# A change to a kernel

A Trainium2 kernel in raw Bass. Each change is traced through the code before it is run; then its result is given, and at the end why.

## The inputs

The reference program's inputs, by name, type and shape:

~~~text
L0_attn_hidden_states: float32 [1, 2048, 512]
L0_attn_w_in: float32 [1284, 512]
L0_attn_conv_w: float32 [768, 4]
L0_attn_conv_b: float32 [768]
L0_attn_A_log: float32 [4]
L0_attn_D: float32 [4]
L0_attn_dt_bias: float32 [4]
L0_attn_w_out: float32 [512, 512]
L0_attn_ln1_w: float32 [512]
L0_attn_ln2_w: float32 [512]
L0_attn_gate_w: float32 [1792, 512]
L0_attn_up_w: float32 [1792, 512]
L0_attn_down_w: float32 [512, 1792]
L0_ffn_qweight: int32 [512, 512]
L0_ffn_scales: float32 [512, 8]
L0_ffn_zeros: float32 [512, 8]
L0_ffn_lora_A: float32 [16, 512]
L0_ffn_lora_B: float32 [512, 16]
L0_ffn_bias: float32 [512]
~~~

## The kernel

This version passes the check below. Parts that the changes do not touch are left out, as marked.

~~~python
import itertools
from contextlib import ExitStack
import concourse.bass as bass
from concourse import mybir
ALU = mybir.AluOpType
ACT = mybir.ActivationFunctionType
F32 = mybir.dt.float32
F16 = mybir.dt.float16
BF16 = mybir.dt.bfloat16
I32 = mybir.dt.int32
AX_X = mybir.AxisListType.X
P = 128
# ... lines 13 to 20 left out
N_WARM = 9
# ... lines 22 to 24 left out
def build(nc, x_in, w_in_t, conv_w, conv_b, a_log, d_skip, dt_bias, w_out_t, ln1_w, ln2_w,
          gate_t, up_t, down_t, q_t, scales_t, zeros_t, lora_a, lora_b_t, bias, out):
    T, DM = x_in.shape
    KB = DM // P
    NPROJ = w_in_t.shape[1]
    H = a_log.shape[1]
    DI = w_out_t.shape[0]
    CONV = conv_w.shape[0]
    CB = CONV // P
    NTAP = conv_w.shape[1]
    ZB = DI // P
    INTER = gate_t.shape[1]
    RANK = lora_a.shape[0]
    ST = 512
    NS = T // ST
    CH = ST // P
    NCH = T // P
    PAIR = 2 * P
# ... lines 43 to 47 left out
    with ctx:
        def sb(name, shape, dt=F32):
            return ctx.enter_context(nc.sbuf_tensor(name, shape, dt))
        def sem(name):
            return ctx.enter_context(nc.semaphore(name))
        w_ffn = [sb(f"w_ffn{p}", [P, KB, DM], F16) for p in range(2)]
        w_in = [sb(f"w_in{p}", [P, KB, NPROJ], F16) for p in range(2)]
        w_out = sb("w_out", [P, H, DM])
        raw_gu = sb("raw_gu", [P, 2, KB, PAIR])
        raw_d = sb("raw_d", [P, 2, DM])
        xs = sb("xs", [P, NCH, DM])
        h2 = sb("h2", [P, 2, KB, T], F16)
        h2T = [h2[:, p, :, :] for p in range(2)]
# ... lines 61 to 73 left out
        x_t = sb("x_t", [P, CH, DM])
        x_half = x_t[:, :, :].rearrange("p j n -> p (j n)").bitcast(F16)
        w_gu = [x_half[:, 2048 * p:2048 * (p + 1)].rearrange("p (g k n) -> p g k n", g=2, k=KB) for p in range(2)]
        n0 = sb("n0", [P, DM])
        hn = sb("hn", [P, DM])
        h2n = sb("h2n", [P, DM])
        n1 = sb("n1", [P, DM])
        n0_p, hn_p, h2n_p = (sb(name, [P, 2, DM], F16) for name in ("n0_p", "hn_p", "h2n_p"))
        x2 = sb("x2", [P, 2, DM])
        junk = sb("junk", [P, DM], BF16)
        pre = sb("pre", [P, 2, ST + NTAP - 1])
        hist = sb("hist", [P, CB, NTAP - 1])
# ... lines 86 to 91 left out
        state = sb("state", [P, H, P])
        early = h2[:, :, :, :].rearrange("p a k t -> p (a k) t").bitcast(F32)
        q_raw = early.bitcast(I32)[:, 0:KB, DM:2 * DM]
# ... lines 95 to 101 stand in the diff
        cT = [cT_all[:, 1024 * s:1024 * (s + 1)].rearrange("p (a k t) -> p a k t", a=2, k=KB) for s in range(NC)]
        o_t = [x_t[:, s, :] for s in range(NC)]
        c_n = [n0[:, :], hn[:, :], h2n[:, :], n1[:, :]]
        c_np = [n0_p[:, :, :], hn_p[:, :, :], h2n_p[:, :, :],
# ... lines 106 to 115 left out
        hb = sb("hb", [P, DM])
        cw = sb("cw", [P, CB, NTAP])
        cb = sb("cb", [P, CB])
        al = sb("al", [P, H])
        dsk = sb("dsk", [P, H])
        dtb = sb("dtb", [P, H])
        ln1 = sb("ln1", [P, KB])
        ln2 = sb("ln2", [P, KB])
# ... lines 124 to 131 left out
        sw = sb("sw", [P, 2])
# ... lines 133 to 152 left out
        NT = CH * H
        dt = sb("dt", [P, 2, NT])
        dA = sb("dA", [P, 3, 2 * NT])
# ... lines 156 to 161 left out
        B_P = (0, 1, 2)
        B_TA, B_TB, B_G, B_CS, B_YT, B_SS = range(2, 8)
        W_IN_PIECES = (slice(DI, DI + 2 * P), slice(DI + 2 * P, NPROJ), slice(0, DI))
        W_BANKS = ((4, 5), (6, 7))
# ... lines 166 to 169 left out
        DT_AT, COL_AT, ROW_AT = 2 * P, 2 * P + 32, 3 * P
        ORDERS = ((0, 1, 2, 4, 5, 3, 6, 7), tuple(range(2 * NS)))
# ... lines 172 to 177 stand in the diff
            return PS[:, b, :].rearrange("p (h q) -> p h q", h=H)
        def chunk_of(t, c):
            return t[:, bass.ds(c, 1), :].rearrange("p o n -> p (o n)")
        def tokens_of(t, c):
            return t[:, :, :, bass.ds(c * P, P)]
        s_x = [sem(f"s_x{j}") for j in range(CH)]
# ... lines 184 to 194 stand in the diff
        e_n0T, e_ffn, e_x1, e_x1_bn, e_x1_var, e_rms1, e_hn_scale = (
            sem(n) for n in "e_n0T e_ffn e_x1 e_x1_bn e_x1_var e_rms1 e_hn_scale".split())
        e_hn_hi, e_hn_lo, e_proj, e_conv, e_hist = (
            sem(n) for n in "e_hn_hi e_hn_lo e_proj e_conv e_hist".split())
        e_tapx, e_taps, e_tanh, e_xbc, e_tanh_z, e_sz, e_dt_mm, e_spx = (
            sem(n) for n in "e_tapx e_taps e_tanh e_xbc e_tanh_z e_sz e_dt_mm e_spx".split())
        e_sp_neg, e_sp_exp, e_dA, e_cs_col, e_xB_tr, e_xB_T, e_cs, e_masked = (
            sem(n) for n in "e_sp_neg e_sp_exp e_dA e_cs_col e_xB_tr e_xB_T e_cs e_masked".split())
        e_Ld, e_wv, e_ecs, e_G, e_S, e_SD, e_cs_cut, e_cs_b = (
            sem(n) for n in "e_Ld e_wv e_ecs e_G e_S e_SD e_cs_cut e_cs_b".split())
        e_Cdec, e_xds, e_Y, e_y, e_dstate, e_state, e_n1, e_wo = (
            sem(n) for n in "e_Cdec e_xds e_Y e_y e_dstate e_state e_n1 e_wo".split())
        e_x2, e_ssq, e_ms, e_rms2, e_h2_hi, e_h2_lo = (
            sem(n) for n in "e_x2 e_ssq e_ms e_rms2 e_h2_hi e_h2_lo".split())
        e_h2T, e_xres, e_ncs, e_gu, e_tanh_g, e_silu_g, e_gated, e_gated_hi = (
            sem(n) for n in "e_h2T e_xres e_ncs e_gu e_tanh_g e_silu_g e_gated e_gated_hi".split())
        e_gated_lo, e_down, e_acc, e_w_gu0, e_w_gu1d, e_w_hi, e_fold, e_wmax = (
            sem(n) for n in "e_gated_lo e_down e_acc e_w_gu0 e_w_gu1d e_w_hi e_fold e_wmax".split())
        e_wmax_all, e_scx, e_wscale, e_dsx, e_descale, e_c_var, e_c_rstd, e_c_scale = (
            sem(n) for n in "e_wmax_all e_scx e_wscale e_dsx e_descale e_c_var e_c_rstd e_c_scale".split())
        e_cn_hi, e_cn_lo, e_cffn, e_c_bias, e_out, e_c_bn = (
            sem(n) for n in "e_cn_hi e_cn_lo e_cffn e_c_bias e_out e_c_bn".split())
        PLAN = {}
        freed = {B_P[0]: (e_x1, 3), B_P[1]: (e_x1, 4), B_P[2]: (e_n0T, 4)}
        turn = itertools.cycle((B_P[2], B_P[0], B_P[1]))
# ... lines 220 to 229 left out
        for c in range(NCH):
# ... lines 231 to 235 left out
            else:
                put(("gu", j, 0), (e_gated, j + 1), B_P[0])
                put(("gu", j, 1), (e_gated, j + 1), B_P[1])
            put(("w", c), (e_x2, c + 1), None if i + 1 < NS else B_P[2])
# ... lines 240 to 246 left out
        def _(sp_):
            def load_x(c, j):
# ... lines 249 to 266 stand in the diff
                cols = bass.ds(p * PAIR, PAIR)
                sp_.dma_start(raw_gu[:, 0, :, :], gate_v[:, :, cols]).then_inc(s_raw, 16)
                sp_.dma_start(raw_gu[:, 1, :, :], up_v[:, :, cols]).then_inc(s_raw, 16)
                sp_.dma_start(raw_d[:, :, :], down_t[cols, :].rearrange("(b p) n -> p b n", p=P)).then_inc(s_raw, 16)
            def across(dst, src, done):
                out_ = dst.rearrange("p a k t -> p (a k) t")
                sp_.dma_start_transpose(out_, src.rearrange("p a n -> p (a n)")).then_inc(done, 16)
            def t0(c):
                sp_.wait_ge(e_n0_lo, c - CH + 1)
                sp_.wait_ge(e_ffn, c - 1)
# ... lines 277 to 283 stand in the diff
                across(tokens_of(h2, c), h2n_p[:, :, :], s_h2T)
            def next_x(c):
                if c + CH < NCH:
                    sp_.wait_ge(e_x1, c + 1)
                    load_x(c + CH, c % CH)
# ... lines 289 to 309 left out
            for p in range(1, NP):
                sp_.wait_ge(e_w_gu1d, p * 2)
                load_pair(p)
            def c_t(c):
                sp_.wait_ge(e_cn_lo, c + 1)
                if c >= NC:
                    sp_.wait_ge(e_cffn, c - NC + 1)
                across(cT[c % NC], c_np[c % NC], s_cT[c % NC])
            for c in range(NC):
                c_t(c)
            for c in range(NCH):
                if c + NC < NCH:
                    c_t(c + NC)
                sp_.wait_ge(e_out, c + 1)
                sp_.dma_start(out[bass.ds(c * P, P), :], o_t[c % NC]).then_inc(s_o[c % NC], 16)
            for k in range(NC):
                sp_.wait_ge(s_o[k], 16 * (NCH // NC))
        @block.gpsimd
        def _(po):
            n_self = [0]
            def chain(ins):
                n_self[0] += 1
                ins.then_inc(e_pool, 1)
                po.wait_ge(e_pool, n_self[0])
            def rsqrt(dst, src):
                return po.tensor_tensor(dst, src, mhalf[:, 0:src.shape[-1]], ALU.pow)
            def shift(dst, r, mean):
                return po.tensor_scalar(dst, r, mean, -1.0, ALU.mult, ALU.mult)
# ... lines 338 to 342 left out
            def xb(c, j):
                po.wait_ge(e_n0_hi, c + 1)
                po.tensor_tensor(x_t[:, j, :], x_t[:, j, :], hb[:, :], ALU.add).then_inc(e_x_bias, 1)
# ... lines 346 to 350 left out
            def scan_c(c, j):
                cols = slice(j * P, (j + 1) * P)
# ... lines 353 to 355 left out
                po.tensor_tensor(xbc[s][:, 2:CB, cols], xbc[s][:, 2:CB, cols], ecs[:, j % 2, :, :], ALU.mult).then_inc(e_Cdec, 1)
# ... lines 357 to 359 left out
            def rms2(c, j):
                po.wait_ge(e_ssq, c + 1)
                po.tensor_scalar(ms[:, c:c + 1], ssq[:, c:c + 1], DOWN / DM, EPS * DOWN, ALU.mult, ALU.add).then_inc(e_ms, 1)
# ... lines 363 to 365 left out
                po.tensor_tensor(chunk_of(xs, c), chunk_of(xs, c), x2[:, j % 2, :], ALU.add).then_inc(e_xres, 1)
            def pair_max(p):
# ... lines 368 to 373 stand in the diff
            chain(po.affine_select(out=rows, in_=rows, compare_op=ALU.is_ge, fill=0.0,
                                   base=GROUP - 1, pattern=[[-P, KB], [-1, P]], channel_multiplier=GROUP))
            po.sem_inc(e_sel, 1)
            chain(po.memset(mhalf[:, :], -0.5))
            chain(po.memset(ident[:, :], 0.0))
            chain(po.affine_select(out=ident[:, :], in_=ident[:, :], compare_op=ALU.not_equal, fill=1.0,
                                   base=0, pattern=[[-1, P]], channel_multiplier=1))
            po.sem_inc(e_id, 1)
            ln0(0, 0)
            chain(po.memset(tri[:, :], 1.0))
            chain(po.affine_select(out=tri[:, :], in_=tri[:, :], compare_op=ALU.is_ge, fill=0.0,
                                   base=0, pattern=[[1, P]], channel_multiplier=-1))
            ln0(1, 1)
            po.wait_ge(s_hb, 16)
            chain(po.tensor_scalar(hb[:, :], hb[:, :], 0.5, None, ALU.mult))
# ... lines 389 to 395 left out
            chain(po.memset(cs_r[:, :], 0.0))
            chain(po.affine_select(out=cs_r[:, :], in_=cs_r[:, :], compare_op=ALU.is_ge, fill=MASKED,
                                   base=0, pattern=[[1, P]], channel_multiplier=-1))
            ln1_chain(1, 1)
            chain(po.tensor_copy(mask_b[:, :], cs_r[:, :]))
            chain(po.tensor_copy(ident_b[:, :], ident[:, :]))
            chain(po.memset(sel_f[:, :], 0.0))
            for n in range(3):
                chain(po.affine_select(out=sel_f[:, :], in_=sel_f[:, :], compare_op=ALU.not_equal, fill=1.0,
                                       base=-2 * NT * n, pattern=[[-1, NT]], channel_multiplier=1))
            ln1_chain(2, 2)
            chain(po.tensor_copy(sel_b[:, :], sel_f[:, :]))
            po.sem_inc(e_const, 1)
            ln1_chain(3, 3)
            po.wait_ge(s_small, 16 * 5)
            for h in range(H):
                chain(po.tensor_scalar(d_diag[:, h, :], ident[:, :], dsk[:, h:h + 1], None, ALU.mult))
# ... lines 413 to 452 left out
            def c_bias(c):
                po.wait_ge(e_cn_hi, c + 1)
                po.tensor_tensor(chunk_of(xs, c), chunk_of(xs, c), hb[:, :], ALU.add).then_inc(e_c_bias, 1)
# ... lines 456 to 462 left out
        def _(ac):
            def hi0(c, j):
# ... lines 465 to 470 stand in the diff
                    last = ac.activation(dst, x_t[:, j, :], ACT.Identity, scale=r0[:, c:c + 1], bias=b0[:, c:c + 1])
                last.then_inc(e_n0_hi, 1)
            def tc0(c):
                ac.wait_ge(e_n0_tr, c + 1)
                if c - 1 > 0:
                    ac.wait_ge(e_ffn, c - 1)
# ... lines 477 to 485 stand in the diff
                ac.wait_ge(e_rms2, c + 1)
                if c > 0:
                    ac.wait_ge(s_h2T, c * 16)
                ac.activation(h2n_p[:, 0, :], x2[:, j % 2, :], ACT.Copy, scale=r2[:, c:c + 1]).then_inc(e_h2_hi, 1)
            def renorm(c):
                if c > 0:
                    ac.wait_ge(e_x2, c)
                ac.activation(n1[:, :], chunk_of(xs, c), ACT.Identity, scale=r1[:, c, 0:1], bias=b1[:, c, 0:1]).then_inc(e_n1, 1)
# ... lines 494 to 496 left out
            def scan1(c, j):
# ... lines 498 to 501 left out
                ac.activation(tm[:, s, :, :], PS[:, B_TB, 0:2 * P].rearrange("p (a t) -> p a t", a=2), ACT.Copy).then_inc(e_xB_T, 1)
# ... lines 503 to 507 left out
            def scan_decay(c, j):
# ... lines 509 to 513 left out
                for h in range(H):
                    last = ac.activation(Ld[:, h, :], heads(B_CS)[:, h, :], ACT.Exp, bias=ncs[:, s, j * H + h:j * H + h + 1])
                last.then_inc(e_Ld, 1)
            def scan2(c, j):
                s = j % 2
                ac.wait_ge(e_wv, c + 1)
                for h in range(H):
                    last = ac.activation(xds[:, s, h, :], tm[:, s, 0, :], ACT.Copy, scale=wv[:, s, h:h + 1])
                last.then_inc(e_xds, 1)
            def hi_gu(x):
                for g in range(2):
                    last = ac.activation(w_gu[0][:, g, :, x * P:(x + 1) * P], raw_gu[:, g, :, x * P:(x + 1) * P], ACT.Copy, scale=sw3[:, g:g + 1])
# ... lines 526 to 531 left out
            def conv(i, b):
# ... lines 533 to 544 left out
                ac.activation(hist[:, b, :], pre[:, w, ST:], ACT.Copy).then_inc(e_hist, 1)
# ... lines 546 to 550 left out
            def tanh_z(i, h):
# ... lines 552 to 554 left out
                ac.activation(th[:, 1, :], bank(PLAN["proj", i, CB + h][0]), ACT.Tanh, scale=d_ih[:, :]).then_inc(e_tanh_z, 1)
# ... lines 556 to 566 left out
            def w_in_hi(piece):
                for k in range(KB):
                    last = ac.activation(w_in[0][:, k, piece], raw_in[:, k, piece], ACT.Copy, scale=lsw[:, k:k + 1])
                last.then_inc(e_whi, 1)
# ... lines 571 to 610 left out
            def prologue():
                hi0(4, 0)
                conv(0, 0)
                hi0(5, 1)
# ... lines 615 to 619 left out
                hi1(4, 0)
                hi0(6, 2)
# ... lines 622 to 625 left out
                hi1(5, 1)
                hi0(7, 3)
# ... lines 628 to 631 left out
                hi1(6, 2)
                hi0(8, 0)
# ... lines 634 to 637 left out
                hi1(7, 3)
                tanh_z(0, 3)
                scan_decay(0, 0)
                scan2(0, 0)
# ... lines 642 to 655 stand in the diff
            tc0(0)
# ... lines 657 to 678 stand in the diff
                if p > 0:
                    ac.wait_ge(e_gu, p * (2 * NS))
                    ac.wait_ge(e_down, p * (NS * CH))
                hi_gu(1)
                ac.activation(w_dn[0], raw_d[:, :, :], ACT.Copy, scale=sw3[:, 2:3]).then_inc(e_w_hi, 1)
            def gate(p, n):
# ... lines 685 to 688 left out
                ac.activation(gt[:, n % 2, :], bank(gu_bank(p, n, 0)), ACT.Tanh, scale=dgh[:, :]).then_inc(e_tanh_g, 1)
                ac.wait_ge(e_gated, s + 1)
                if k >= NS:
# ... lines 692 to 695 left out
                    dst = mB[0][:, i % 2, :]
                else:
                    dst = mA[0][:, k, :]
                ac.activation(dst, gp[:, n % 2, :], ACT.Copy).then_inc(e_gated_hi, 1)
# ... lines 700 to 712 left out
            def c_hi(c, k):
# ... lines 714 to 716 left out
                for dst in (c_n[k], c_np[k][:, 0, :]):
                    last = ac.activation(dst, chunk_of(xs, c), ACT.Identity, scale=rC[:, c:c + 1], bias=bC[:, c:c + 1])
# ... lines 719 to 722 left out
        def _(ve):
            n_self = [0]
            def chain(ins):
                n_self[0] += 1
                ins.then_inc(e_dve, 1)
                ve.wait_ge(e_dve, n_self[0])
            def link(ins, s, count):
# ... lines 730 to 739 stand in the diff
                link_(ve.tensor_scalar(sw_.bitcast(I32), pw_.bitcast(I32), 0x7F800000, None, ALU.bitwise_xor))
                link_(ve.tensor_scalar(sw_, sw_, 2.0 ** (W_TOP - 1), None, ALU.mult))
# ... lines 742 to 749 left out
            def prep0(c, j):
                ve.wait_ge(s_x[j], (c * 1 + (CH - j)) * (16 // CH))
# ... lines 752 to 758 stand in the diff
                ve.wait_ge(s_q[k], 16)
                ve.wait_ge(e_parts, k + 1)
                chain(ve.scalar_tensor_tensor(wf[:, k, :], bank(s_), LORA_SCALE, q_raw[:, k, :], ALU.mult, ALU.mult))
                ve.scalar_tensor_tensor(wf[:, k, :], bank(z), LORA_SCALE, wf[:, k, :], ALU.mult, ALU.add).then_inc(e_wf, 1)
            def ffn_max():
                ve.wait_ge(e_wf, KB)
                for k in range(KB):
                    chain(ve.tensor_reduce(mxf[:, k:k + 1], wf[:, k, :], AX_X, ALU.max, apply_absolute_value=True))
                ve.tensor_reduce(mx[:, 0:1], mxf[:, :], AX_X, ALU.max).then_inc(e_max, 1)
            def max_row(n):
                ve.wait_ge(e_maxT, n + 1)
                ve.tensor_reduce(mx1[:, n:n + 1], PS[0:1, B_MAX, MAX_AT[n]:MAX_AT[n] + P], AX_X, ALU.max).then_inc(e_max1, 1)
            def max_all(n):
                ve.wait_ge(e_all, n + 1)
                chain(ve.tensor_copy(mxa[:, n:n + 1], PS[:, B_MAX, MAX_AT[n] + P:MAX_AT[n] + P + 1]))
            def ffn_scale():
                max_all(0)
                power_of_two(pw[:, 0:1], sw[:, 0:1], mxa[:, 0:1], chain)
                ve.sem_inc(e_scale, 1)
# ... lines 778 to 786 stand in the diff
                chain(ve.tensor_tensor(mxk[:, :], mxk[:, :], ln1[:, :], ALU.mult))
                ve.tensor_reduce(mx[:, 1:2], mxk[:, :], AX_X, ALU.max, apply_absolute_value=True).then_inc(e_max, 1)
            def w_in_scale():
                max_all(1)
                power_of_two(pw[:, 1:2], sw[:, 1:2], mxa[:, 1:2], chain)
                chain(ve.tensor_scalar(lsw[:, :], ln1[:, :], sw[:, 1:2], None, ALU.mult))
                ve.sem_inc(e_scale, 1)
            def small_scales():
                chain(ve.tensor_scalar(d_i[:, :], pw[:, 1:2], 2.0 ** -W_TOP / ACT_SCALE, None, ALU.mult))
                chain(ve.tensor_scalar(d_ih[:, :], d_i[:, :], 0.5, None, ALU.mult))
                ve.wait_ge(s_small, 16 * 5)
                chain(ve.tensor_scalar(cw[:, :, :], cw[:, :, :], d_ih[:, :], None, ALU.mult))
                chain(ve.tensor_scalar(cb[:, :], cb[:, :], 0.5, None, ALU.mult))
                ve.wait_ge(e_aexp, 1)
# ... lines 801 to 807 stand in the diff
                                                   ALU.mult, ALU.subtract)
                last.then_inc(e_wlo, 1)
            def lo(pair_, src):
                return ve.tensor_tensor(pair_[:, 1, :], src, pair_[:, 0, :], ALU.subtract)
            def lo0(c, j):
                ve.wait_ge(e_n0_hi, c + 1)
# ... lines 814 to 820 stand in the diff
                                        ALU.mult, ALU.subtract).then_inc(e_h2_lo, 1)
            def x1_stats(c, j, b):
                ve.wait_ge(e_ffn, c + 1)
                ve.wait_ge(e_x_bias, c + 1)
                link(ve.scalar_tensor_tensor(chunk_of(xs, c), bank(b), 0.5 / ACT_SCALE if c < CH else d_f[:, :], x_t[:, j, :], ALU.mult, ALU.add),
                     e_x1, c + 1)
                stats(chunk_of(xs, c), mv1[:, c, :], st6[:, 1, :], e_x1_bn, c * 2, e_x1_var)
            def cut_decay(i, k):
# ... lines 829 to 834 left out
                elif k == 1:
                    ve.wait_ge(e_cs_cut, base + 1)
                    ve.tensor_tensor(cs_r[0:3 * NT, :], rows[0:3 * NT], cs_b[0:3 * NT, :], ALU.subtract).then_inc(e_cs_cut, 1)
                elif k == 2:
                    ve.wait_ge(e_cs_cut, base + 2)
                    ve.tensor_copy(cs_b[0:3 * NT, :], cs_r[0:3 * NT, :]).then_inc(e_cs_cut, 1)
                else:
                    ve.wait_ge(e_cs_cut, base + 3)
                    ve.tensor_tensor(cs_b[0:NT, :], cs_r[0:NT, :], cs_b[0:NT, :], ALU.subtract).then_inc(e_cs_b, 1)
# ... lines 844 to 857 left out
            def gated(c, j):
                cols = slice(j * P, (j + 1) * P)
# ... lines 860 to 872 left out
            def residual2(c, j):
# ... lines 874 to 877 left out
                ve.tensor_tensor(x2[:, j % 2, :], n1[:, :], bank(PLAN["w", c][0]), ALU.add).then_inc(e_x2, 1)
            def taps(i, b, beside=None):
# ... lines 880 to 882 left out
                for k in range(NTAP - 1):
                    if k > 0:
                        ve.wait_ge(e_tapx, base + k)
                    ins = ve.scalar_tensor_tensor(xbc[i % 2][:, b, :], pre[:, w, k:k + ST], cw[:, b, k:k + 1], xbc[i % 2][:, b, :],
# ... lines 887 to 893 left out
            def silu_z(i, h):
                ve.wait_ge(e_tanh_z, i * ZB + (h + 1))
                ve.scalar_tensor_tensor(szs[i % 2][:, h, :], th[:, 1, :], 1.0, bank(PLAN["proj", i, CB + h][0]), ALU.add, ALU.mult).then_inc(e_sz, 1)
# ... lines 897 to 916 left out
            def lo_gu(x):
                cols = slice(x * P, (x + 1) * P)
# ... lines 919 to 925 left out
            def cut_b(p):
                ve.wait_ge(e_w_hi, p * 2 + 2)
                lo_gu(1).then_inc(e_w_gu1d, 1)
                ve.scalar_tensor_tensor(w_dn[1].rearrange("p b n -> p (b n)"), raw_d[:, :, :].rearrange("p b n -> p (b n)"), sw3[:, 2:3],
                                        w_dn[0].rearrange("p b n -> p (b n)"), ALU.mult, ALU.subtract).then_inc(e_w_gu1d, 1)
            def softplus(i, k):
                base = i * N_SP
                v, m, u, s1, s2, q = (sp[:, n, :] for n in range(6))
                def rep(t):
                    return t[:, :].unsqueeze(1).broadcast_to([P, CH, H])
                def four(t):
                    return t.rearrange("p (c h) -> p c h", c=CH)
                if k == 0:
                    ve.wait_ge(e_dt_mm, i + 1)
                    ve.scalar_tensor_tensor(four(v), four(PS[:, B_TB, DT_AT:DT_AT + NT]), d_i[:, :], rep(dtb), ALU.mult, ALU.add).then_inc(e_spx, 1)
                elif k == 1:
                    ve.wait_ge(e_spx, base + 1)
                    ve.tensor_scalar(m, v, -1.0, None, ALU.mult).then_inc(e_spx, 1)
                elif k == 2:
                    ve.wait_ge(e_spx, base + 2)
                    ve.tensor_tensor(m, m, v, ALU.min).then_inc(e_sp_neg, 1)
                elif k == 3:
                    ve.wait_ge(e_sp_exp, i + 1)
                    ve.tensor_scalar(s1, u, 2.0, None, ALU.add).then_inc(e_spx, 1)
                elif k == 4:
                    ve.wait_ge(e_spx, base + 3)
                    ve.reciprocal(s2, s1).then_inc(e_spx, 1)
                elif k == 5:
                    ve.wait_ge(e_spx, base + 4)
                    ve.tensor_tensor(s1, u, s2, ALU.mult).then_inc(e_spx, 1)
                elif k == 6:
                    ve.wait_ge(e_spx, base + 5)
                    ve.tensor_tensor(s2, s1, s1, ALU.mult).then_inc(e_spx, 1)
                elif k == 7:
                    ve.wait_ge(e_spx, base + 6)
                    ve.tensor_scalar(q, s2, 1.0 / 15, None, ALU.mult).then_inc(e_spx, 1)
                elif k < 14:
                    ve.wait_ge(e_spx, base + (k - 1))
                    ve.scalar_tensor_tensor(q, q, 1.0 / (13 - 2 * (k - 8)), s2, ALU.add, ALU.mult).then_inc(e_spx, 1)
                elif k == 14:
                    ve.wait_ge(e_spx, base + 13)
                    ve.scalar_tensor_tensor(q, q, 1.0, s1, ALU.add, ALU.mult).then_inc(e_spx, 1)
                elif k == 15:
                    ve.tensor_scalar(v, v, 0.0, None, ALU.max).then_inc(e_spx, 1)
                elif k == 16:
                    ve.wait_ge(e_spx, base + 15)
                    ve.scalar_tensor_tensor(dt[:, i % 2, :], q, 2.0, v, ALU.mult, ALU.add).then_inc(e_spx, 1)
                else:
                    ve.wait_ge(e_spx, base + N_SP)
                    ve.tensor_tensor(dA[:, :, 0:NT], *(t.unsqueeze(1).broadcast_to([P, 3, NT]) for t in (dt[:, i % 2, :], a_all[:, :])),
                                     ALU.mult).then_inc(e_dA, 1)
# ... lines 977 to 984 left out
            def prologue():
# ... lines 986 to 1002 left out
                x1_stats(5, 1, PLAN["f", 5][0])
                prep0(7, 3)
# ... lines 1005 to 1009 left out
                softplus(0, 15)
                softplus(0, 16)
                softplus(0, 17)
                silu(0, 4)
                x1_stats(6, 2, PLAN["f", 6][0])
                prep0(8, 0)
# ... lines 1016 to 1025 left out
                x1_stats(7, 3, PLAN["f", 7][0])
                prep0(9, 1)
# ... lines 1028 to 1031 left out
            def step(c):
# ... lines 1033 to 1035 left out
                if c > 0:
                    i_late = (c - 1) // CH + 1
                    if i_late < NS:
# ... lines 1039 to 1050 stand in the diff
                    slot_b(i_late, q)
                if a + 1 < NCH:
                    lo0(a + 1, (a + 1) % CH)
# ... lines 1054 to 1065 left out
                if a + 2 < NCH:
                    prep0(a + 2, (a + 2) % CH)
# ... lines 1068 to 1080 left out
                if i + 1 < NS:
                    slot_a(i + 1, SLOTS[j][0], {1: 9}.get(j))
                    if j == 0:
                        softplus(i + 1, 0)
                        softplus(i + 1, 1)
                        softplus(i + 1, 2)
# ... lines 1087 to 1094 left out
                    gate_lo(0, j)
            prep0(0, 0)
            zero_rows()
# ... lines 1098 to 1105 stand in the diff
            x1_stats(0, 0, B_P[0])
            max_row(0)
# ... lines 1108 to 1124 stand in the diff
            def descale(p):
                back = 2.0 ** -W_TOP / ACT_SCALE
                ve.tensor_scalar(dgh[:, :], pw3[:, 0:1], 0.5 * back, None, ALU.mult)
                link(ve.tensor_scalar(d_tmp[:, :], pw3[:, 0:1], pw3[:, 1:2], pw3[:, 2:3], ALU.mult, ALU.mult), e_dsx, p + 1)
                ve.tensor_scalar(d_d[:, :], d_tmp[:, :], 0.5 * back * back / GATED_SCALE * 2.0 ** -W_TOP, None, ALU.mult).then_inc(e_descale, 1)
            def gate_up(p, n):
# ... lines 1131 to 1133 left out
                link(ve.scalar_tensor_tensor(gt[:, w, :], gt[:, w, :], 1.0, bank(gu_bank(p, n, 0)), ALU.add, ALU.mult), e_silu_g, s + 1)
                ve.scalar_tensor_tensor(gp[:, w, :], gt[:, w, :], GATED_SCALE, bank(gu_bank(p, n, 1)), ALU.mult, ALU.mult).then_inc(e_gated, 1)
            def gate_lo(p, n):
# ... lines 1137 to 1139 left out
                ve.tensor_tensor(lo_, gp[:, n % 2, :], hi, ALU.subtract).then_inc(e_gated_lo, 1)
# ... lines 1141 to 1144 left out
            def down(p, i):
                for t in range(CH):
                    ve.wait_ge(e_down, p * (NS * CH) + (i * CH + t + 1))
                    c = i * CH + t
                    ve.scalar_tensor_tensor(xs[:, c, :], bank(4 + t), d_d[:, :], xs[:, c, :], ALU.mult, ALU.add).then_inc(e_acc, 1)
# ... lines 1150 to 1180 left out
            def c_lo(c, k):
                ve.wait_ge(e_cn_hi, c + 1)
                lo(c_np[k], c_n[k]).then_inc(e_cn_lo, 1)
            def c_out(c, k):
# ... lines 1185 to 1188 left out
                ve.scalar_tensor_tensor(o_t[k], bank(k), d_f[:, :], chunk_of(xs, c), ALU.mult, ALU.add).then_inc(e_out, 1)
# ... lines 1190 to 1204 left out
        def _(pe):
# ... lines 1206 to 1210 left out
            def ffn_parts(k):
                s_, z = W_BANKS[k % 2]
# ... lines 1213 to 1224 stand in the diff
            def proj(i, q):
                b, freed = PLAN["proj", i, q]
# ... lines 1227 to 1242 stand in the diff
                        last = product(PS[:, B_TB, DT_AT + j * H:DT_AT + (j + 1) * H],
                                       lambda a, b, k: h2T[a][:, k, (i * CH + j) * P:(i * CH + j + 1) * P],
                                       lambda a, b, k: w_in[b][:, k, NPROJ - H:NPROJ], KB)
                    last.then_inc(e_dt_mm, 1)
            def csm(i):
                pe.wait_ge(e_dA, i + 1)
                if i > 0:
                    pe.wait_ge(e_xB_T, (i - 1) * CH + 4)
                pe.matmul(PS[:, B_TB, COL_AT:COL_AT + NT], tri[:, :], dA[:, 0, 0:NT], start=True, stop=True)
                pe.matmul(PS[0:K_CS, B_TB, ROW_AT:ROW_AT + P], dA[:, :, :].rearrange("p r n -> p (r n)")[:, 0:K_CS], tri[:, :],
                          start=True, stop=True).then_inc(e_cs_col, 1)
            def s1(c):
                i, j = divmod(c, CH)
                cols = slice(j * P, (j + 1) * P)
# ... lines 1257 to 1267 left out
                for n in range(2):
                    last = pe.transpose(PS[:, B_TB, n * P:(n + 1) * P], xbc[i % 2][:, n, cols], ident[:, :])
                last.then_inc(e_xB_tr, 1)
            def decay_rows(b, j, alone):
                for h in range(H):
                    n = j * H + h
                    last = pe.matmul(heads(b)[:, h, :], sel_b[0:K_CS, n:n + 1].broadcast_to([K_CS, P]), cs_b[0:K_CS, :],
                                     start=alone, stop=alone or h == H - 1)
                return last
            def s1_mask(c):
                pe.wait_ge(e_ecs, c + 1)
                pe.matmul(heads(B_CS), ident_b[:, :], mask_b[:, :].unsqueeze(1).broadcast_to([P, H, P]), start=True, stop=False)
                decay_rows(B_CS, c % CH, False).then_inc(e_masked, 1)
            def s1_bc(c):
                i, j = divmod(c, CH)
                cols = slice(j * P, (j + 1) * P)
# ... lines 1284 to 1287 left out
                pe.matmul(heads(B_G), xbc[i % 2][:, 1, cols], xbc[i % 2][:, 2:CB, cols], start=True, stop=True).then_inc(e_G, 1)
# ... lines 1289 to 1295 left out
            def s2_state(c, j):
                s = j % 2
                cols = slice(j * P, (j + 1) * P)
# ... lines 1299 to 1310 left out
            def w(c):
# ... lines 1312 to 1317 left out
                for h in range(H):
                    last = pe.matmul(bank(b), y[:, h, (c % CH) * P:(c % CH + 1) * P], w_out[:, h, :], start=h == 0, stop=h == H - 1)
                last.then_inc(e_wo, 1)
            def prologue():
# ... lines 1322 to 1332 left out
                csm(0)
# ... lines 1334 to 1339 left out
            def step(c):
# ... lines 1341 to 1348 left out
                if c + 1 < NCH:
                    s1_mask(c + 1)
# ... lines 1351 to 1360 stand in the diff
                if i + 1 < NS:
                    for q in SLOTS[j][1:]:
                        proj(i + 1, q)
            def keep_warm(n):
                for _ in range(n):
                    pe.matmul(bank(B_SS), junk[:, 0:P], junk[:, :], start=True, stop=True)
# ... lines 1367 to 1373 left out
            def first_f(c):
                pe.wait_ge(e_n0T, c + 1)
                if c - 1 > 0:
                    pe.wait_ge(e_x1, c - 1)
                for k in range(KB):
                    if c == 0:
                        pe.wait_ge(e_wf, k + 1)
                    last = pe.matmul(bank(B_P[c % 2]), nT32[c % 2][:, k, :], wf[:, k, :], start=k == 0, stop=k == KB - 1)
                last.then_inc(e_ffn, 1)
            def max_turn(n):
                pe.wait_ge(e_max, n + 1)
                pe.transpose(PS[0:1, B_MAX, MAX_AT[n]:MAX_AT[n] + P], mx[:, n:n + 1], ident[:, :]).then_inc(e_maxT, 1)
            def max_spread(n):
                pe.wait_ge(e_max1, n + 1)
                pe.matmul(PS[:, B_MAX, MAX_AT[n] + P:MAX_AT[n] + P + 1], tri[0:1, :], mx1[0:1, n:n + 1], start=True, stop=True).then_inc(e_all, 1)
            pe.wait_ge(e_zero, 1)
            keep_warm(N_WARM)
            pe.wait_ge(s_la, 64)
# ... lines 1392 to 1394 left out
            pe.wait_ge(e_id, 1)
            first_t0(0)
            ffn_parts(2)
# ... lines 1398 to 1411 stand in the diff
            prologue()
            def gate_up(p, n):
# ... lines 1414 to 1420 left out
                if p == 0 and x == 0:
                    pe.wait_ge(s_h2T, (k + 1) * CH * 16)
# ... lines 1423 to 1425 left out
                elif p == 0 and n == EARLY_GU:
# ... lines 1427 to 1432 left out
                for g in range(2):
                    last = product(bank(gu_bank(p, n, g)), lambda a, b, kb: w_gu[b][:, g, kb, x * P:(x + 1) * P],
# ... lines 1435 to 1438 left out
            def down(p, i):
# ... lines 1440 to 1442 left out
                for t in range(CH):
# ... lines 1444 to 1446 left out
                    cols = slice(t * P, (t + 1) * P)
                    product(bank(4 + t), lambda a, b, kb: (mA[a][:, i, cols] if kb == 0 else mB[a][:, i % 2, cols]),
# ... lines 1449 to 1459 left out
            def c_f(c, k):
# ... lines 1461 to 1463 left out
                product(bank(k), lambda a, b, kb: cT[k][:, a, kb, :], lambda a, b, kb: w_ffn[b][:, kb, :], KB).then_inc(e_cffn, 1)
# ... lines 1465 to 1506 left out
~~~

## The check

Each version is built for the chip and then run in the instruction-level simulator with its race detector on. The run must end, and the outputs must be finite and agree with the reference within bounds. A version can fail by a data race, a semaphore race, a deadlock, NaN or inf, wrong values, a read of memory that it has not written, or a refusal by the build. The simulator fills memory that was never written with NaN and refuses most reads of bytes that still belong to an earlier tile.

## Change 1, to the kernel above

~~~diff
--- before.py
+++ after.py
@@ -95,7 +95,6 @@
         wf = early[:, KB:2 * KB, DM:2 * DM]
         NG = zeros_t.shape[0]
         R_LORA = 32
-        K_W = R_LORA + RANK
         zt, sc, w_rows, sel_rows = (early[:, n, 0:DM] for n in range(4))
         nT32 = [n_T[:, 2 * s * KB * P:2 * (s + 1) * KB * P].bitcast(F32).rearrange("p (k t) -> p k t", k=KB) for s in range(2)]
         cT_all = raw_gu[:, :, :, :].rearrange("p g k n -> p (g k n)").bitcast(F16)
@@ -172,6 +171,10 @@
         EARLY_GU = 4
         def order_of(p):
             return ORDERS[min(p, 1)]
+        def hn_of(c):
+            return (h2n if c < CH and c % 2 else hn)[:, :]
+        def hn_parts(c):
+            return ((hn_p, n0_p, h2n_p, hn_p)[c] if c < CH else hn_p)[:, :, :]
         def bank(b):
             return PS[:, b, :]
         def heads(b):
@@ -184,11 +187,11 @@
         s_q = [sem(f"s_q{k}") for k in range(KB)]; s_la = sem("s_la"); s_small = sem("s_small"); s_hb = sem("s_hb"); s_ln1 = sem("s_ln1"); s_alog = sem("s_alog")
         s_win = [sem(f"s_win{k}") for k in range(KB)]; s_wout = sem("s_wout"); s_raw = sem("s_raw")
         s_o = [sem(f"s_o{k}") for k in range(NC)]
-        s_n0T = sem("s_n0T"); s_hT = sem("s_hT"); s_h2T = sem("s_h2T")
+        s_n0T = sem("s_n0T"); s_hT = sem("s_hT"); s_h1 = [sem(f"s_h1{c}") for c in range(CH)]; s_h2T = sem("s_h2T")
         s_cT = [sem(f"s_cT{k}") for k in range(NC)]
         e_const = sem("e_const"); e_parts = sem("e_parts")
-        e_max = sem("e_max"); e_maxT = sem("e_maxT"); e_max1 = sem("e_max1"); e_all = sem("e_all"); e_wsum = sem("e_wsum"); e_scale = sem("e_scale"); e_whi = sem("e_whi"); e_wlo = sem("e_wlo")
-        e_id = sem("e_id"); e_zero = sem("e_zero"); e_wzero = sem("e_wzero"); e_zs = sem("e_zs")
+        e_max = sem("e_max"); e_maxT = sem("e_maxT"); e_max1 = sem("e_max1"); e_all = sem("e_all"); e_wsum = sem("e_wsum"); e_scale = sem("e_scale"); e_whi = sem("e_whi"); e_wlo = sem("e_wlo"); e_fhi = sem("e_fhi"); e_flo = sem("e_flo")
+        e_id = sem("e_id"); e_zero = sem("e_zero"); e_wzero = sem("e_wzero"); e_szero = sem("e_szero"); e_zs = sem("e_zs")
         e_aexp = sem("e_aexp"); e_sel = sem("e_sel"); e_wf = sem("e_wf"); e_dve = sem("e_dve"); e_pool = sem("e_pool")
         e_x_bn, e_x_var, e_x_rstd, e_x_scale, e_x_bias, e_n0_hi, e_n0_lo, e_n0_tr = (
             sem(n) for n in "e_x_bn e_x_var e_x_rstd e_x_scale e_x_bias e_n0_hi e_n0_lo e_n0_tr".split())
@@ -249,18 +252,18 @@
                 sp_.dma_start(x_t[:, j, :], x_in[bass.ds(c * P, P), :]).then_inc(s_x[j], 16)
             q_v = q_t.rearrange("(k p) n -> p k n", p=P)
             w_in_v = w_in_t.rearrange("(k p) n -> p k n", p=P)
-            load_x(0, 0)
-            sp_.dma_start(zt[0:NG, :], zeros_t).then_inc(s_la, 16)
-            sp_.dma_start(sc[0:NG, :], scales_t).then_inc(s_la, 16)
-            sp_.dma_start(sel_rows[R_LORA:K_W, :], lora_a).then_inc(s_la, 16)
-            sp_.dma_start(w_rows[R_LORA:K_W, :], lora_b_t).then_inc(s_la, 16)
             for k in range(KB):
+                load_x(k, k)
                 sp_.dma_start(q_raw[:, k, :], q_v[:, k, :]).then_inc(s_q[k], 16)
-                if k + 1 < KB:
-                    load_x(k + 1, k + 1)
+            sp_.dma_start(hb[:, :], bias.broadcast_to([P, DM])).then_inc(s_hb, 16)
             for k in range(KB):
                 sp_.dma_start(raw_in[:, k, :], w_in_v[:, k, :]).then_inc(s_win[k], 16)
             sp_.dma_start(w_out[:, :, :], w_out_t.rearrange("(h p) n -> p h n", p=P)).then_inc(s_wout, 16)
+            sp_.dma_start(cw[:, :, :], conv_w.rearrange("(b p) t -> p b t", p=P)).then_inc(s_small, 16)
+            sp_.dma_start(cb[:, :], conv_b).then_inc(s_small, 16)
+            sp_.dma_start(dsk[:, :], d_skip.broadcast_to([P, H])).then_inc(s_small, 16)
+            sp_.dma_start(dtb[:, :], dt_bias.broadcast_to([P, H])).then_inc(s_small, 16)
+            sp_.dma_start(ln2[:, :], ln2_w).then_inc(s_small, 16)
             gate_v = gate_t.rearrange("(k p) f -> p k f", p=P)
             up_v = up_t.rearrange("(k p) f -> p k f", p=P)
             def load_pair(p):
@@ -277,7 +280,7 @@
                 across(nT[c % 2], n0_p[:, :, :], s_n0T)
             def t1(c):
                 sp_.wait_ge(e_hn_lo, c + 1)
-                across(tokens_of(h2, c), hn_p[:, :, :], s_hT)
+                across(tokens_of(h2, c), hn_parts(c), s_h1[c] if c < CH else s_hT)
             def t2(c):
                 sp_.wait_ge(e_h2_lo, c + 1)
                 sp_.wait_ge(e_proj, (c // CH + 1) * NPL)
@@ -368,6 +371,8 @@
                 po.wait_ge(e_wmax, p + 1)
                 po.partition_all_reduce(mxa3[:, :], mx3[:, :], P, bass.bass_isa.ReduceOp.max).then_inc(e_wmax_all, 1)
             rows = sel_rows[0:R_LORA, :].rearrange("p (k r) -> p k r", k=KB)
+            po.memset(sel_rows[32:64, :], 0.0).then_inc(e_szero, 1)
+            po.memset(sel_rows[64:P, :], 0.0).then_inc(e_szero, 1)
             chain(po.memset(rows, float(RANK)))
             chain(po.affine_select(out=rows, in_=rows, compare_op=ALU.is_ge, fill=0.0,
                                    base=0, pattern=[[P, KB], [1, P]], channel_multiplier=-GROUP))
@@ -465,6 +470,8 @@
                 ac.wait_ge(e_x_scale, c + 1)
                 if 0 < c <= CH:
                     ac.wait_ge(e_n0_tr, c)
+                if c == CH:
+                    ac.wait_ge(s_h1[1], 16)
                 elif c > CH:
                     ac.wait_ge(s_n0T, (c - CH) * 16)
                 for dst in ((n0[:, :],) if c < CH else (n0[:, :], n0_p[:, 0, :])):
@@ -477,9 +484,15 @@
                 ac.activation(nT32[c % 2].rearrange("p k t -> p (k t)"), bank(B_TA), ACT.Copy).then_inc(e_n0T, 1)
             def hi1(c, j):
                 ac.wait_ge(e_hn_scale, c + 1)
-                if c > 0:
-                    ac.wait_ge(s_hT, c * 16)
-                for dst in (hn[:, :], hn_p[:, 0, :]):
+                if c > CH:
+                    ac.wait_ge(s_hT, (c - CH) * 16)
+                elif c == CH:
+                    ac.wait_ge(s_h1[CH - 1], 16)
+                elif c == CH - 1:
+                    ac.wait_ge(s_h1[0], 16)
+                if 2 <= c < CH:
+                    ac.wait_ge(e_hn_lo, c - 1)
+                for dst in (hn_of(c), hn_parts(c)[:, 0, :]):
                     last = ac.activation(dst, chunk_of(xs, c), ACT.Identity, scale=r1[:, c, 1:2], bias=b1[:, c, 1:2])
                 last.then_inc(e_hn_hi, 1)
             def hi2(c, j):
@@ -642,14 +655,14 @@
             def w_in_sum(k):
                 ac.wait_ge(s_win[k], 16)
                 ac.activation(stage[:, :].bitcast(BF16)[:, k * NPROJ:(k + 1) * NPROJ], raw_in[:, k, :], ACT.Abs, accum_out=mxk[:, k:k + 1]).then_inc(e_wsum, 1)
-            ac.dma_start(hb[:, :], bias.broadcast_to([P, DM])).then_inc(s_hb, 16)
+            ac.wait_ge(e_wzero, 2)
+            ac.dma_start(sc[0:NG, :], scales_t).then_inc(s_la, 16)
+            ac.dma_start(zt[0:NG, :], zeros_t).then_inc(s_la, 16)
+            ac.dma_start(w_rows[R_LORA:R_LORA + RANK, :], lora_b_t).then_inc(s_la, 16)
+            ac.wait_ge(e_szero, 2)
+            ac.dma_start(sel_rows[R_LORA:R_LORA + RANK, :], lora_a).then_inc(s_la, 16)
+            ac.dma_start(al[:, :], a_log.broadcast_to([P, H])).then_inc(s_alog, 16)
             ac.dma_start(ln1[:, :], ln1_w).then_inc(s_ln1, 16)
-            ac.dma_start(al[:, :], a_log.broadcast_to([P, H])).then_inc(s_alog, 16)
-            ac.dma_start(cw[:, :, :], conv_w.rearrange("(b p) t -> p b t", p=P)).then_inc(s_small, 16)
-            ac.dma_start(cb[:, :], conv_b).then_inc(s_small, 16)
-            ac.dma_start(dsk[:, :], d_skip.broadcast_to([P, H])).then_inc(s_small, 16)
-            ac.dma_start(dtb[:, :], dt_bias.broadcast_to([P, H])).then_inc(s_small, 16)
-            ac.dma_start(ln2[:, :], ln2_w).then_inc(s_small, 16)
             hi0(0, 0)
             ac.wait_ge(s_alog, 16)
             ac.activation(a_neg[:, :], al[:, :], ACT.Exp).then_inc(e_aexp, 1)
@@ -657,22 +670,21 @@
             hi0(1, 1)
             tc0(1)
             hi0(2, 2)
+            tc0(2)
             w_in_sum(0)
+            hi0(3, 3)
             w_in_sum(1)
-            tc0(2)
-            hi0(3, 3)
-            w_in_sum(2)
-            w_in_sum(3)
             tc0(3)
             hi1(0, 0)
-            ac.wait_ge(e_scale, 1)
-            for k in range(KB):
-                ac.activation(w_ffn[0][:, k, :], wf[:, k, :], ACT.Copy, scale=sw[:, 0:1]).then_inc(e_whi, 1)
+            w_in_sum(2)
             hi1(1, 1)
+            w_in_sum(3)
             hi1(2, 2)
+            hi1(3, 3)
             ac.wait_ge(e_scale, 2)
             w_in_hi(W_IN_PIECES[0])
-            hi1(3, 3)
+            for k in range(KB):
+                ac.activation(w_ffn[0][:, k, :], wf[:, k, :], ACT.Copy, scale=sw[:, 0:1]).then_inc(e_fhi, 1)
             w_in_hi(W_IN_PIECES[1])
             w_in_hi(W_IN_PIECES[2])
             def cut_b(p):
@@ -730,10 +742,12 @@
                 ins.then_inc(s, 1)
                 ve.wait_ge(s, count)
             ve.memset(junk[:, :], 0.0).then_inc(e_zero, 1)
-            ve.memset(w_rows[0:R_LORA, :], 0.0).then_inc(e_wzero, 1)
-            chain(ve.memset(hist[:, :, :], 0.0))
-            chain(ve.memset(state[:, :, :], 0.0))
-            chain(ve.memset(dA[:, :, :], 0.0))
+            ve.memset(sc[:, :], 0.0).then_inc(e_wzero, 1)
+            ve.memset(w_rows[:, :], 0.0).then_inc(e_wzero, 1)
+            def clear():
+                chain(ve.memset(hist[:, :, :], 0.0))
+                chain(ve.memset(state[:, :, :], 0.0))
+                chain(ve.memset(dA[:, :, :], 0.0))
             def power_of_two(pw_, sw_, top, link_):
                 link_(ve.tensor_scalar(top, top, TINY, None, ALU.max))
                 link_(ve.tensor_scalar(pw_.bitcast(I32), top.bitcast(I32), 0x7F800000, None, ALU.bitwise_and))
@@ -752,7 +766,7 @@
                 stats(x_t[:, j, :], mv0[:, c, :], st6[:, 0, :], e_x_bn, c * 2, e_x_var)
             def zero_rows():
                 ve.wait_ge(s_la, 64)
-                ve.wait_ge(e_wzero, 1)
+                ve.wait_ge(e_wzero, 2)
                 ve.scalar_tensor_tensor(w_rows[0:NG, :], zt[0:NG, :], -1.0, sc[0:NG, :], ALU.mult, ALU.mult).then_inc(e_zs, 1)
             def ffn_weight(k):
                 s_, z = W_BANKS[k % 2]
@@ -778,9 +792,9 @@
                 chain(ve.tensor_scalar(d_f[:, :], pw[:, 0:1], 0.5 * 2.0 ** -W_TOP / ACT_SCALE, None, ALU.mult))
             def ffn_lo():
                 for k in range(KB):
-                    ve.wait_ge(e_whi, k + 1)
+                    ve.wait_ge(e_fhi, k + 1)
                     ve.scalar_tensor_tensor(w_ffn[1][:, k, :], wf[:, k, :], sw[:, 0:1], w_ffn[0][:, k, :],
-                                            ALU.mult, ALU.subtract).then_inc(e_wlo, 1)
+                                            ALU.mult, ALU.subtract).then_inc(e_flo, 1)
             def w_in_bound():
                 ve.wait_ge(s_ln1, 16)
                 ve.wait_ge(e_wsum, KB)
@@ -801,7 +815,7 @@
                 chain(ve.tensor_scalar(a_all[:, :].rearrange("p (c h) -> p c h", c=CH),
                                        a_neg[:, :].unsqueeze(1).broadcast_to([P, CH, H]), -1.0, None, ALU.mult))
             def w_in_lo(n):
-                ve.wait_ge(e_whi, KB + n + 1)
+                ve.wait_ge(e_whi, n + 1)
                 piece = W_IN_PIECES[n]
                 for k in range(KB):
                     last = ve.scalar_tensor_tensor(w_in[1][:, k, piece], raw_in[:, k, piece], lsw[:, k:k + 1], w_in[0][:, k, piece],
@@ -814,7 +828,7 @@
                 lo(n0_p, n0[:, :]).then_inc(e_n0_lo, 1)
             def lo1(c, j):
                 ve.wait_ge(e_hn_hi, c + 1)
-                lo(hn_p, hn[:, :]).then_inc(e_hn_lo, 1)
+                lo(hn_parts(c), hn_of(c)).then_inc(e_hn_lo, 1)
             def lo2(c):
                 ve.wait_ge(e_h2_hi, c + 1)
                 ve.scalar_tensor_tensor(h2n_p[:, 1, :], x2[:, c % 2, :], r2[:, c:c + 1], h2n_p[:, 0, :],
@@ -1039,12 +1053,12 @@
                         late = SLOTS[(c - 1) % CH][1:]
                 if late:
                     slot_a(i_late, late[0], {1: 3, 2: 12}.get(j))
+                    if j == 2 and i + 1 < NS:
+                        for k in range(15, 18):
+                            softplus(i + 1, k)
                     for q in late[1:]:
                         slot_a(i_late, q, {1: 6}.get(j))
                     slot_b(i_late, late[0])
-                if j == 2 and i + 1 < NS:
-                    for k in range(15, 18):
-                        softplus(i + 1, k)
                 if a < NCH:
                     x1_stats(a, a % CH, PLAN["f", a][0])
                 for q in late[1:]:
@@ -1098,8 +1112,8 @@
             ffn_weight(0)
             prep0(1, 1)
             ffn_weight(1)
+            prep0(2, 2)
             ffn_weight(2)
-            prep0(2, 2)
             ffn_weight(3)
             prep0(3, 3)
             ffn_max()
@@ -1108,17 +1122,18 @@
             x1_stats(1, 1, B_P[1])
             lo1(0, 0)
             ffn_scale()
-            w_in_bound()
-            ffn_lo()
             x1_stats(2, 2, B_P[0])
             lo1(1, 1)
+            w_in_bound()
+            clear()
+            x1_stats(3, 3, B_P[1])
             max_row(1)
-            x1_stats(3, 3, B_P[1])
             lo1(2, 2)
             w_in_scale()
-            w_in_lo(0)
             lo1(3, 3)
             small_scales()
+            w_in_lo(0)
+            ffn_lo()
             prep0(4, 0)
             w_in_lo(1)
             w_in_lo(2)
@@ -1213,12 +1228,14 @@
                 cols = slice(k * P, (k + 1) * P)
                 if k >= 2:
                     pe.wait_ge(e_wf, k - 1)
-                pe.matmul(bank(s_), sel_rows[0:NG, cols], sc[0:NG, :], start=True, stop=True)
+                pe.matmul(bank(s_), sel_rows[:, cols], sc[:, :], start=True, stop=True)
                 if k == 0:
                     pe.wait_ge(e_zs, 1)
-                pe.matmul(bank(z), sel_rows[0:K_W, cols], w_rows[0:K_W, :], start=True, stop=True).then_inc(e_parts, 1)
+                pe.matmul(bank(z), sel_rows[:, cols], w_rows[:, :], start=True, stop=True).then_inc(e_parts, 1)
             def f(c):
                 b, freed = PLAN["f", c]
+                if c == CH:
+                    pe.wait_ge(e_flo, KB)
                 pe.wait_ge(s_n0T, (c - CH + 1) * 16)
                 pe.wait_ge(*freed)
                 product(bank(b), lambda a, b, k: nT[c % 2][:, a, k, :], lambda a, b, k: w_ffn[b][:, k, :], KB).then_inc(e_ffn, 1)
@@ -1227,16 +1244,19 @@
                 at = DI + q * P if q < CB else (q - CB) * P
                 tokens = slice(i * ST, (i + 1) * ST)
                 if q == 0:
-                    pe.wait_ge(s_hT, (i + 1) * CH * 16)
                     if i == 0:
-                        pe.wait_ge(e_wlo, KB + 1)
+                        for c in range(CH):
+                            pe.wait_ge(s_h1[c], 16)
+                        pe.wait_ge(e_wlo, 1)
+                    else:
+                        pe.wait_ge(s_hT, i * CH * 16)
                 if i == 0 and q == CB:
-                    pe.wait_ge(e_wlo, KB + 3)
+                    pe.wait_ge(e_wlo, 3)
                 pe.wait_ge(*freed)
                 product(bank(b), lambda a, b, k: w_in[b][:, k, at:at + P], lambda a, b, k: h2T[a][:, k, tokens], KB).then_inc(e_proj, 1)
                 if q == 0:
                     if i == 0:
-                        pe.wait_ge(e_wlo, KB + 2)
+                        pe.wait_ge(e_wlo, 2)
                     else:
                         pe.wait_ge(e_xB_T, (i - 1) * CH + 2)
                     for j in range(CH):
@@ -1351,10 +1371,10 @@
                 s2_inner(c, j)
                 if c + 1 < NCH:
                     s1_bc(c + 1)
-                if j == 2 and i + 1 < NS:
-                    csm(i + 1)
                 if i + 1 < NS:
                     proj(i + 1, SLOTS[j][0])
+                    if j == 2:
+                        csm(i + 1)
                 else:
                     gate_up(0, j)
                 w(c)
@@ -1398,14 +1418,15 @@
             first_t0(1)
             ffn_parts(3)
             first_f(0)
-            max_turn(0)
             first_t0(2)
             first_f(1)
-            max_spread(0)
+            max_turn(0)
             first_t0(3)
             first_f(2)
+            max_spread(0)
+            first_f(3)
             max_turn(1)
-            first_f(3)
+            keep_warm(2 * N_WARM)
             max_spread(1)
             keep_warm(2 * N_WARM)
             pe.wait_ge(e_const, 1)
~~~

### Trace

1. Hunks in order.
 - `K_W` goes.
 - `hn_of` and `hn_parts` spread chunks 0–3 over hn/h2n and hn_p/n0_p/h2n_p.
 - New semaphores: `s_h1[0..3]`, `e_fhi`, `e_flo`, `e_szero`.
 - SP loads x and q in pairs and takes hb and the five s_small loads. ACT takes sc, zt and the two LoRA loads.
 - `t1` signals `s_h1[c]` for c<4.
 - Pool zeroes sel_rows 32:128.
 - `hi0` and `hi1` get new waits. ACT order changes, and the w_ffn high halves move to `e_fhi`.
 - DVE zeroes all of sc and w_rows. `clear()` moves later. `ffn_lo` counts on `e_flo`, and `w_in_lo` counts from 1.
 - Softplus 15–17 move up. The DVE start order changes.
 - `ffn_parts` contracts over 128 rows. `f(4)`, `proj`, `csm` and the PE start order change.

2. Sizes. q_raw and wf fill `early[:, .., DM:2*DM]`, and a bank holds 512 fp32. DM=512, KB=4, CH=4 and T=2048 fit, so there are 16 chunks and NS=4. The loop `load_x(k, k)` over KB loads exactly four chunks. `prep0` asks `(c + CH - j) * 4` = 16 for each of c=0..3, which one load gives.

3. Does any of the 128 contraction rows hold unwritten bytes?
 - sc: `ve.memset(sc[:, :], 0.0)` covers all rows, then rows 0:NG are loaded.
 - w_rows: the full memset, then rows 32:32+RANK by DMA, then 0:NG by `zero_rows`.
 - sel_rows: 0:32 by `memset(rows...)`, 32:64 and 64:P by the two Pool memsets, then the lora_a rows.
 - sc is zero where sel_rows holds lora_a, so the first product gains nothing. All 128 rows are finite.

4. Is that order enforced? ACT runs `wait_ge(e_wzero, 2)` before the sc and w_rows loads and `wait_ge(e_szero, 2)` before lora_a. PE runs `wait_ge(s_la, 64)`, four loads of 16, so all four are complete and both memset pairs precede. The DMA page says only the full increment means landed; 64 can be met only by all four. The `e_sel` wait on PE lies in lines left out and concerns rows 0:32, unchanged. zt is read only in 0:NG. `e_zs` still guards w_rows at k=0.

5. t1(0) overwrites h2 tokens 0–127, which are bytes of zt, sc, w_rows and sel_rows. It waits for `e_hn_lo` 1, from lo1(0), after hi1(0), after x1_stats(0), after `e_ffn` 1. first_f(0) is behind ffn_parts(3) on PE, where matmuls complete in order. Every reader of those rows is done.

6. wf lives in tokens 1024–2047 and is now read later. Chunk 8 is the first to touch it. Its hn depends on f(8), behind f(4) with `wait_ge(e_flo, KB)`, which follows both the ACT and DVE reads. That also orders w_ffn's two halves before their first product.

7. Buffer reuse by chunk.
 - hn: c=0,2. hi1(2) waits `e_hn_lo` 1, so lo1(0) has read it.
 - h2n: c=1,3. hi1(3) waits `e_hn_lo` 2.
 - hn_p: c=0,3. hi1(3) waits `s_h1[0]`. hi1(4) waits `s_h1[3]`, which also implies lo1(2) and lo1(3).
 - n0_p: c=1, and hi0 writes it first at c=4, after `ac.wait_ge(s_h1[1], 16)`.
 - h2n_p: c=2, then hi2(0), which has no direct wait on `s_h1[2]`. It needs `e_rms2` 1, so x2(0), w(0) and the scan fed by proj(0,0), which waits on all four `s_h1`. The chain closes it.

8. Counts on s_hT. t1(4) is now its first increment. hi1(5) waits 16, hi1(15) waits 176. proj(1) waits 64 (chunks 4–7), proj(3) waits 192 (chunks 4–15). Each t1(c) beyond 4 is issued after hi1(c) saw the earlier one complete, so no two transposes share the semaphore in flight. Chunks 0–2 can be in flight together, but each has its own, and all are on the SP stream.

9. Counts on e_whi/e_wlo. w_in pieces give 1, 2, 3. proj(0,0) waits 1 for columns DI..DI+2P. The dt product waits 2, which also covers q=2. q=CB waits 3. All reachable. Whether a left-out line still waits on an old total cannot be seen.

10. Start-up walk for a cycle.
 - PE: first_f(0), t0(2), f(1), max_turn(0), t0(3), f(2), max_spread(0), f(3), max_turn(1), max_spread(1).
 - DVE reaches ffn_max without needing e_ffn. x1_stats(0) needs f(0). max_row(0) needs max_turn(0), behind t0(2) and f(1), which need hi0(2) and tc0(1) only.
 - lo1(0) needs hi1(0), after tc0(3), which needs t0(3) and e_ffn 2. ffn_scale needs max_spread(0), behind f(2), which needs tc0(2) and e_x1 1. All earlier.
 - x1_stats(2), lo1(1), then w_in_bound needs four w_in_sum; the fourth follows hi1(1). x1_stats(3) needs f(3), which needs e_x1 2 and tc0(3).
 - max_row(1) needs max_turn(1), needing e_max 2 from w_in_bound. lo1(2), then w_in_scale, then lo1(3).
 - ACT passes hi1(3) and then waits `e_scale` 2, already given by DVE. ffn_lo follows w_in_lo(0) on DVE as its hi follows w_in_hi(0) on ACT. No cycle.

11. Can the new keep_warm between max_turn(1) and max_spread(1) hit bank B_MAX while DVE reads? B_MAX is left out. The earlier keep_warm, directly after max_spread(1), already ran beside max_all(1)'s read with nothing ordering them, and that version passed the race detector, so B_MAX is not B_SS=7. Bank 7's own reader, ffn_weight(3), is covered by `e_wf` 4 in first_f(0).

12. `clear()` later: hist, state and dA are first read after ACT passes `e_scale` 2, or after later PE products. clear is chained before w_in_scale's increment. softplus(0,17) writes dA afterwards on DVE.

13. Softplus 15–17 now sit under `if late`. At j=2, i_late = i+1, and `late[0]` is given step 12 there, so late must be non-empty. Steps 12–14 still precede 15. They run once per strip, as before.

14. csm after proj at j=2: it waits e_dA, given earlier on DVE than before, and `e_xB_T` i*CH+4, from ACT's `scan1` of chunk c+1, which follows PE's s1 of chunk c+1, already issued. Could DVE wait for csm before freeing the bank that proj needs? The freed pairs and cut_decay calls are partly left out; no printed line shows such a loop.

15. Forecast. Nothing printed fails. The riskiest new access is hi0(4) writing n0_p, lent to chunk 1; `ac.wait_ge(s_h1[1], 16)` closes it. What remains is the unseen bank plan around csm. A pass is expected.

Verdict before the run: it passes the check (chance of passing: 80 in 100).

### Result

The version passed the check.

## Why change 1 passed

A near version failed with a semaphore race:

~~~text
SemaphoreRace: Activation (I-880) waits for semaphore $124 s_hT >= 16, which can be met by SP (I-77) (incremented it to 16) and also by SP (I-85) (incremented it to 48): on hardware the wait may pass after either.
~~~

From that version to this one:

~~~diff
--- before.py
+++ after.py
@@ -188,5 +188,5 @@
         s_win = [sem(f"s_win{k}") for k in range(KB)]; s_wout = sem("s_wout"); s_raw = sem("s_raw")
         s_o = [sem(f"s_o{k}") for k in range(NC)]
-        s_n0T = sem("s_n0T"); s_hT = sem("s_hT"); s_h2T = sem("s_h2T")
+        s_n0T = sem("s_n0T"); s_hT = sem("s_hT"); s_h1 = [sem(f"s_h1{c}") for c in range(CH)]; s_h2T = sem("s_h2T")
         s_cT = [sem(f"s_cT{k}") for k in range(NC)]
         e_const = sem("e_const"); e_parts = sem("e_parts")
@@ -281,5 +281,5 @@
             def t1(c):
                 sp_.wait_ge(e_hn_lo, c + 1)
-                across(tokens_of(h2, c), hn_parts(c), s_hT)
+                across(tokens_of(h2, c), hn_parts(c), s_h1[c] if c < CH else s_hT)
             def t2(c):
                 sp_.wait_ge(e_h2_lo, c + 1)
@@ -472,5 +472,5 @@
                     ac.wait_ge(e_n0_tr, c)
                 if c == CH:
-                    ac.wait_ge(s_hT, 2 * 16)
+                    ac.wait_ge(s_h1[1], 16)
                 elif c > CH:
                     ac.wait_ge(s_n0T, (c - CH) * 16)
@@ -485,8 +485,10 @@
             def hi1(c, j):
                 ac.wait_ge(e_hn_scale, c + 1)
-                if c >= CH:
-                    ac.wait_ge(s_hT, c * 16)
+                if c > CH:
+                    ac.wait_ge(s_hT, (c - CH) * 16)
+                elif c == CH:
+                    ac.wait_ge(s_h1[CH - 1], 16)
                 elif c == CH - 1:
-                    ac.wait_ge(s_hT, 16)
+                    ac.wait_ge(s_h1[0], 16)
                 if 2 <= c < CH:
                     ac.wait_ge(e_hn_lo, c - 1)
@@ -1243,7 +1245,10 @@
                 tokens = slice(i * ST, (i + 1) * ST)
                 if q == 0:
-                    pe.wait_ge(s_hT, (i + 1) * CH * 16)
                     if i == 0:
+                        for c in range(CH):
+                            pe.wait_ge(s_h1[c], 16)
                         pe.wait_ge(e_wlo, 1)
+                    else:
+                        pe.wait_ge(s_hT, i * CH * 16)
                 if i == 0 and q == CB:
                     pe.wait_ge(e_wlo, 3)
~~~

The weak place is the signal of `t1` for chunks 0–3. `hn_parts` spreads those four chunks over three pair buffers, with chunk 3 back on chunk 0's `hn_p`, so `hi1(1)` and `hi1(2)` no longer wait for the previous transpose, and several of SP's transposes can be in flight together. A wait for one of them alone needs a semaphore that the others in flight do not raise, and the line `across(tokens_of(h2, c), hn_parts(c), s_h1[c] if c < CH else s_hT)` gives it.

The near version put them all on `s_hT`. Its message says that Activation's wait for `s_hT >= 16` can be met by SP (I-77), which brings it to 16, or by SP (I-85), to 48. The only wait for 16 there is the `c == CH - 1` branch of `hi1`, which is about to overwrite `hn_p`, the source of chunk 0's transpose. That I-77 is chunk 0 and I-85 chunk 2 is likely, from the counts. This version waits for `s_h1[0]`, which one transfer alone can raise.

From chunk 5 on `hi1(c)` waits for `s_hT` at `(c - CH) * 16`, so the earlier transpose is complete before the next is issued, and the shared count is sound.

The rule is the message's; the DMA page agrees: transfers in flight that share a semaphore can fill each other's count, so a wait for only some of them is unsafe unless the others' increments are ordered after the wait or after the increments it counts.

On a chip. No chip run of this version is shown, and a pass in the simulator leaves that open.

The trace in hindsight. Step 8 decided it: it sees that chunks 0–2 can be in flight together and that each has its own semaphore. Step 7 matches each reused buffer with its wait.

Step 15 ranks `n0_p` in `hi0(4)` as riskiest; the near version's message instead hit the wait in `hi1(3)`, which step 7 had closed.

Step 11 rests on the left-out value of `B_MAX`, inferred from the earlier version's pass. Step 14 and parts of steps 4 and 9 rest on left-out lines. The pass settles, for the checker, the doubts about `csm` and old `e_whi` totals.

To carry over. When a change gives successive DMA transfers separate buffers and drops the wait that kept one in flight at a time, check that each wait for only some of the transfers now in flight together is on a semaphore that the others do not raise, or that their increments are ordered after the wait or after those it counts, and that waits on the shared one are recounted.
